# A change to a kernel

A Trainium2 kernel in raw Bass. Each change is traced through the code before it is run; then its result is given, and at the end why.

## The inputs

From the reference program:

~~~python
kernel_name = 'mk_cond_seq_d2_seqx_r4_c9cc2d'
~~~

The reference program's inputs, by name, type and shape:

~~~text
x: float32 [128, 64, 256]
itok_B_0_7: int32 [128]
itok_B_0_15: int32 [128]
L0_cond_Wi: float32 [8, 256, 1024]
L0_cond_bi: float32 [8, 1024]
L0_cond_Wo: float32 [8, 1024, 256]
L0_cond_bo: float32 [8, 256]
L0_cond_gamma: float32 [8, 256]
L0_cond_beta: float32 [8, 256]
L1_cond_down_W: float32 [64, 256]
L1_cond_down_b: float32 [64]
L1_cond_up_W: float32 [256, 64]
L1_cond_up_b: float32 [256]
L1_cond_expert_W: float32 [16, 64, 64]
L1_cond_expert_b: float32 [16, 64]
L1_cond_domain_emb: float32 [16, 64]
L1_cond_ln_gamma: float32 [256]
L1_cond_ln_beta: float32 [256]
~~~

## The kernel

This version passes the check below. Parts that the changes do not touch are left out, as marked.

~~~python
import concourse.bass as bass
from concourse import mybir
from contextlib import ExitStack
B, S, D = 128, 64, 256
E0, I = 8, 1024
# ... lines 6 to 13 stand in the diff
QC = WCH // 2
FIRST_CHUNKS = NCH
SLOTS_W = 4
XS, HS, WS = 8.0, 8.0, 512.0
# ... lines 18 to 30 stand in the diff
    ctx = ExitStack()
    with ctx:
        def sb(name, shape, dt=fp32):
            return ctx.enter_context(nc.sbuf_tensor(name, shape, dt))
        def pb(name, shape):
            return ctx.enter_context(nc.psum_tensor(name, shape, fp32))
        def sem(name):
            return ctx.enter_context(nc.semaphore(name))
        W = [sb(f"W{c}", [P, E0, 2, 2, QC], f16) for c in range(NCH)]
        w_flat = [w[:, :, :, :, :].rearrange("p e u r q -> p (e u r q)") for w in W]
        PLACE = 2 * WCH
        stage = sb("stage", [P, SLOTS_W, WCH])
        g_t = sb("g_t", [P, E0 * D])
        bi_c = sb("bi_c", [P, E0 * KI])
        gb_c = sb("gb_c", [P, E0 * 2 * KD])
# ... lines 46 to 53 left out
        sel = sb("sel", [P, SLOTS], f16)
        parts = sb("parts", [P, D], f16)
        bo_parts = sb("bo_parts", [P, D], f16)
        x_nat = sb("x_nat", [P, 2, D])
        x_T = sb("x_T", [P, 2, KD, P])
# ... lines 59 to 65 stand in the diff
        st1 = sb("st1", [P, 9])
# ... lines 67 to 73 stand in the diff
        a1 = sb("a1", [P, P])
        a1s = sb("a1s", [P, 2, P], f16)
        a1_own = a1s[:, :, :].rearrange("p n t -> p (n t)")
# ... lines 77 to 83 left out
        def early(c, *shape):
            n = shape[0] if len(shape) == 1 else shape[0] * shape[1]
            a = home(c, E0 - 1)[:, taken[c]:taken[c] + n]
            taken[c] += n
            return a if len(shape) == 1 else a.rearrange("p (a b) -> p a b", b=shape[1])
# ... lines 89 to 91 left out
        oh_all = early(3, 4, GROUP)
        sel9 = early(3, 4, GROUP)
        ones = early(3, P)
        rows9 = early(4, D)
        u_s = early(4, D)
# ... lines 97 to 103 stand in the diff
        rest = early(7, D)
        exb = early(6, E1)
        emb = early(6, E1)
# ... lines 107 to 113 stand in the diff
        cols = sb("cols", [P, 5])
        onehot = early(7, E0)
        two_pairs = early(7, E0)
        key = early(7, E0)
        count_i = early(7, E0).bitcast(i32)
        even_i = early(7, E0).bitcast(i32)
# ... lines 120 to 125 stand in the diff
        idx = sb("idx", [1, IDX_LEN], i32)
        p_h = [pb(f"p_h{n}", [P, KI, P]) for n in range(2)]
        p_o = pb("p_o", [P, 512])
        p_t = pb("p_t", [P, 512])
        p_d = pb("p_d", [P, 512])
        p_u = pb("p_u", [P, 512])
# ... lines 132 to 142 left out
        first_in = [sem(f"first_in{n}") for n in range(FIRST_CHUNKS)]
        w_in = [sem(f"w_in{n}") for n in range(SLOTS_W)]
# ... lines 145 to 147 left out
        CHUNK_READY, FIRST_READY, SRC_READY, TILE_READY, ALL_READY = 1, 2, 3, 4, 5
# ... lines 149 to 151 left out
        sort_step = sem("sort_step")
        pool_step = sem("pool_step")
        onehot_ready = sem("onehot_ready")
        counted = sem("counted")
# ... lines 156 to 162 stand in the diff
        turned = sem("turned")
        wt_ready = sem("wt_ready")
        embb_ready = sem("embb_ready")
# ... lines 166 to 179 left out
        w_hi = sem("w_hi")
        w_lo = sem("w_lo")
        xhi_done = sem("xhi_done")
        x_split = sem("x_split")
        bi_done = sem("bi_done")
        s1_half = sem("s1_half")
        gelu_half = sem("gelu_half")
        hhi_half = sem("hhi_half")
        hlo_half = sem("hlo_half")
# ... lines 189 to 192 left out
        rs1_done = sem("rs1_done")
        rs2_done = sem("rs2_done")
        z1_done = sem("z1_done")
# ... lines 196 to 201 stand in the diff
        a1_hi = sem("a1_hi")
        a1_lo = sem("a1_lo")
# ... lines 204 to 212 left out
        def need(eng, s, value):
            if isinstance(value, int) and value <= 0:
                return
            eng.wait_ge(s, value)
        def index(eng, at, top):
            return nc.values_load(idx[0:1, bass.ds(at, 1)], engines=[eng.engine], min_val=0, max_val=top,
                                  skip_runtime_bounds_check_because="the sorting clips every index")
        def indices(eng, at, count, top):
            return nc.values_load_multi_w_load_instructions(
                idx[0:1, bass.ds(at, count)], engines=[eng.engine], min_val=0, max_val=top,
                skip_runtime_bounds_check_because="the sorting clips every index")[1]
        HALF = [slice(0, A), slice(A, 2 * A)]
        def own(parts_n):
# ... lines 226 to 245 stand in the diff
        def w_loads(i, slot_n):
            if isinstance(i, int):
                return 16 * ((i - slot_n) // SLOTS_W + 1)
            return (i - slot_n) * (16 // SLOTS_W) + 16
# ... lines 250 to 256 stand in the diff
                sp.dma_start(ew[n][HALF[0], :, :], t["expert_W"][:, n * E1 // 2:(n + 1) * E1 // 2, :])\
                  .then_inc(expert_in, 16)
            for n in range(2):
                sp.dma_start(upT[HALF[n], :], t["up_W"]).then_inc(up_in, 16)
            for n in range(2):
                half = HALF[n]
# ... lines 263 to 271 stand in the diff
                    sp.dma_start(x_T[:, parity, :, S * n:S * n + S],
                                 t["xT"][bass.ds(b[n] * P, P), :].rearrange("p (k s) -> p k s", k=KD))\
                      .then_inc(xT_in[parity], 16)
            def load_natural(b, i, parity):
                need(sp, r1_done, i - 1)
                for n in range(2):
                    sp.dma_start(x_nat[S * n:S * n + S, parity, :], t["x"][bass.ds(b[n] * S, S), :])\
                      .then_inc(xnat_in[parity], 16)
            def load_later(j, expert, m, slot_n):
                if not isinstance(j, int) or j >= SLOTS_W:
                    sp.wait_ge(w_lo, j - (SLOTS_W - 1))
                sp.dma_start(stage[:, slot_n, :], t["w"][bass.ds((expert + m) * P, P), :]).then_inc(w_in[slot_n], 16)
            def first_chunk(place_n):
                return index(sp, IDX_CHUNK + place_n, CHUNKS - NCH)
            sp.wait_ge(idx_ready, CHUNK_READY)
            expert = first_chunk(0)
            for m in FIRST_ORDER:
                sp.dma_start(first_stage[m], t["w"][bass.ds((expert + m) * P, P), :]).then_inc(first_in[m], 16)
            sp.wait_ge(idx_ready, SRC_READY)
# ... lines 291 to 294 left out
            sp.dma_start(g_t[:, :], t["gamma"].partition_broadcast(P)).then_inc(g_in, 16)
            for dst, name in ((lng, "ln_gamma"), (lnb, "ln_beta")):
                sp.dma_start(dst[:, :], t[name].partition_broadcast(P)).then_inc(ln_in, 16)
            sp.wait_ge(idx_ready, ALL_READY)
            def step(i, parity, four, weights):
                if weights:
                    if weights[0] == 0:
# ... lines 302 to 317 stand in the diff
        @block.gpsimd
        def _(pool):
            pool.iota(cols[:, 0:1], [[0, 1]], base=0, channel_multiplier=1,
# ... lines 321 to 328 left out
            pool.memset(cols[:, 1:2], 1.0).then_inc(iota_ready, 1)
# ... lines 330 to 337 left out
            def link(ins):
                n_pool[0] += 1
                ins.then_inc(pool_step, 1)
                pool.wait_ge(pool_step, n_pool[0])
# ... lines 342 to 359 left out
            def split_rows(whole, left, half, dst):
                for n in range(PARTS):
                    high = half[:, n * D:n * D + D]
                    link(pool.tensor_copy(high, whole if n == 0 else left))
                    at = slice(GROUP * n, GROUP * n + GROUP)
                    link(pool.tensor_copy(dst[at, :], high[at, :]))
                    if n < PARTS - 1:
                        link(pool.tensor_tensor(left, whole if n == 0 else left, high, ALU.subtract))
            pool.wait_ge(b_ready, 1)
            split_rows(b_s[:, :], b_rest, b_16, bo_parts)
# ... lines 370 to 378 stand in the diff
                if exists(i - 5):
                    last = y[:, 1 - parity, :]
                    pool.wait_ge(z2_done, i - 4)
                    pool.wait_ge(hlo_half, 2 * min(i, TILES) - 1 if isinstance(i, int) else 2 * i - 1)
                    if isinstance(i, int) and i == 5:
                        pool.wait_ge(ln_in, 2 * 16)
                    pool.tensor_tensor(last, last, lng[:, :], ALU.mult).then_inc(zg_done, 1)
                    pool.wait_ge(zg_done, i - 4)
                    pool.tensor_tensor(last, last, lnb[:, :], ALU.add).then_inc(y_done, 1)
                if exists(i - 3):
# ... lines 389 to 396 stand in the diff
                if exists(i - 4):
                    pool.wait_ge(mv2_done, i - 3)
# ... lines 399 to 405 stand in the diff
                    need(pool, up_done, i - 3)
                    pool.tensor_copy(sel_tile[:, four, :].rearrange("p (n s) -> p n s", n=2),
                                     sel[:, bass.ds(2 * i, 2)].unsqueeze(2).to_broadcast([P, 2, S]))\
                        .then_inc(sel_done, 1)
                if exists(i + 1):
                    gather_bi(e_next, i + 1, 1 - parity)
                if isinstance(i, int) and i == 1:
                    pool.wait_ge(u_ready, 1)
                    pool.wait_ge(w_first, 1)
                    split_rows(u_s[:, :], rest[:, :], part_16, parts)
                    pool.sem_inc(parts_ready, 1)
            run(pool, step)
        @block.scalar
        def _(act):
            def high(out, place_n, staged):
                return nc.scalar.activation(W[out][:, bass.ds(place_n, 1), :, 0, :],
                                            staged.rearrange("p (a u q) -> p a u q", a=1, u=2), ACT.Copy, scale=WS)
            act.dma_start(exb[HALF[0], :], t["expert_b"]).then_inc(emb_in, 16)
            act.dma_start(emb[HALF[0], :], t["emb"]).then_inc(emb_in, 16)
# ... lines 425 to 427 left out
            act.dma_start(bi_c[:, :], t["bi"]).then_inc(cols_in, 16)
            act.dma_start(gb_c[:, :], t["gb"]).then_inc(cols_in, 16)
# ... lines 430 to 444 left out
            act.wait_ge(idx_ready, FIRST_READY)
# ... lines 446 to 457 left out
            for n, m in enumerate(FIRST_ORDER):
# ... lines 459 to 461 left out
                high(m, 0, first_stage[m]).then_inc(w_first_hi, 1)
            act.wait_ge(up_in, 2 * 16)
            nc.scalar.activation(ctab[:, E1:ENTRIES, 0, :], upT[:, :].unsqueeze(1).to_broadcast([P, 2, D]),
                                 ACT.Copy, scale=CS).then_inc(c_plain_hi, 1)
            copy_round(1, both)
            act.wait_ge(u_summed, 1)
            nc.scalar.copy(u_s[:, :], p_t[:, D:2 * D]).then_inc(u_ready, 1)
            def gelu(i, parity, half):
                if half == 0:
                    act.wait_ge(bi_done, i + 1)
# ... lines 472 to 491 stand in the diff
                    if isinstance(i, int) and i == 3:
                        act.wait_ge(adapter_in, 6 * 16)
                    nc.scalar.activation(a1[:, :], p_d[:, 0:P], ACT.Gelu, bias=downb[:, :]).then_inc(a1_done, 1)
                    act.wait_ge(a1_done, i - 2)
                    need(act, up_done, i - 3)
                    nc.scalar.activation(own(P), a1[:, :].rearrange("p (n s) -> p n s", n=2), ACT.Copy, scale=AS)\
# ... lines 498 to 503 stand in the diff
                    copy_round(2 + i, [p_t[:, :], p_d[:, :]])
                if exists(i - 2):
# ... lines 506 to 513 stand in the diff
            run(act, step, NCH)
        @block.vector
        def _(dve):
            n_sort = [0]
            def link(ins):
                n_sort[0] += 1
                ins.then_inc(sort_step, 1)
                dve.wait_ge(sort_step, n_sort[0])
# ... lines 522 to 524 left out
            def rows(a, n):
                return a.unsqueeze(1).to_broadcast([a.shape[0], n, a.shape[1]])
# ... lines 527 to 537 left out
            v.tensor_scalar(onehot[:, :], iota_e, cols[:, 3:4], None, ALU.is_equal).then_inc(onehot_ready, 1)
            dve.wait_ge(tok_in[1], 16)
            link(v.tensor_copy(tok[:, 1:2], tok_i[:, 1:2]))
            link(v.tensor_scalar(tmp[:, 2:3], tok[:, 1:2], -1.0, float(E1), ALU.max, ALU.min))
            link(v.tensor_scalar(tmp[:, 0:1], tmp[:, 2:3], 0.0, float(E1 + 1), ALU.is_lt, ALU.mult))
            link(v.tensor_scalar(tmp[:, 1:2], tmp[:, 2:3], float(E1), None, ALU.is_ge))
            link(v.tensor_tensor(tmp[:, 3:4], tmp[:, 2:3], tmp[:, 0:1], ALU.add))
# ... lines 545 to 551 stand in the diff
            link(v.tensor_tensor(ahead[:, :, :], rows(key[:, :], E0), wide(key[:, :]), ALU.is_gt))
            link(v.tensor_reduce(place[:, :], ahead[:, :, :], AX.X, ALU.add))
# ... lines 554 to 568 stand in the diff
            sp_idx = idx[:, IDX_SP:IDX_PE].rearrange("a (t r) -> a t r", r=6)
            src = p_t[0:1, 0:SLOTS].rearrange("a (t n) -> a t n", n=2)
            v.tensor_copy(sp_idx[:, 0:TILES, 0:2], src).then_inc(idx_ready, 1)
            v.tensor_copy(sp_idx[:, 0:TILES - 2, 2:4], src[:, 2:TILES, :]).then_inc(idx_ready, 1)
            iota_d = rows(iota_g[:, 0:ENTRIES], PARTS)
            v.tensor_scalar(oh_all[:, 0:PARTS, 0:ENTRIES], iota_d, tmp[:, 2:3], AS * CS, ALU.is_equal,
                            ALU.mult)\
                .then_inc(cols_ready, 1)
            v.tensor_scalar(oh_all[:, 0:PARTS, ENTRIES:ENTRIES + E0], rows(onehot[:, :], PARTS), AS * CS, None,
                            ALU.mult).then_inc(cols_ready, 1)
            dve.wait_ge(tile_rows, 1)
            pe_idx = idx[:, IDX_PE:IDX_PE + 4 * STEPS].rearrange("a (t r) -> a t r", r=4)
            v.tensor_copy(pe_idx[:, 4:TILES + 4, 2:4], p_d[0:1, 0:SLOTS].rearrange("a (t n) -> a t n", n=2))\
                .then_inc(sort_step, 1)
            by_tile = p_d[0:1, SLOTS:3 * SLOTS].rearrange("a (r t n) -> a r t n", r=2, n=2)
# ... lines 584 to 594 stand in the diff
                                       ALU.mult, ALU.subtract).then_inc(x_split, 1)
            def low(out, place_n, staged):
                return v.scalar_tensor_tensor(W[out][:, bass.ds(place_n, 1), :, 1, :],
                                              staged.rearrange("p (a u q) -> p a u q", a=1, u=2),
                                              WS, W[out][:, bass.ds(place_n, 1), :, 0, :], ALU.mult, ALU.subtract)
            def low_round(r, banks):
                for n in range(2):
                    dve.wait_ge(c_hi, 2 * r + n + 1)
                    e = slice(4 * r + n, 4 * r + n + 3, 2)
                    v.scalar_tensor_tensor(ctab[:, e, 1, :], banks[n].rearrange("p (a d) -> p a d", d=D), CS,
                                           ctab[:, e, 0, :], ALU.mult, ALU.subtract).then_inc(c_copied, 1)
            both = [ph_flat[1][:, 0:WCH], ph_flat[1][:, WCH:2 * WCH]]
            for n, m in enumerate(FIRST_ORDER):
# ... lines 608 to 610 left out
                low(m, 0, first_stage[m]).then_inc(w_first, 1)
                if n == 3:
                    low_round(0, both)
            dve.wait_ge(c_plain_hi, 1)
# ... lines 615 to 632 stand in the diff
                if exists(i - 2):
                    dve.wait_ge(s2_done, i - 1)
                    dve.wait_ge(xnat_in[parity], loads(i - 2, parity, 2))
                    v.scalar_tensor_tensor(r1[:, :], p_o[:, 0:D], 1.0 / (HS * WS), x_nat[:, parity, :],
                                           ALU.mult, ALU.add).then_inc(r1_done, 1)
# ... lines 638 to 640 left out
                if exists(i - 4):
                    dve.wait_ge(up_done, i - 3)
                    dve.wait_ge(yg_done, i - 3)
                    v.scalar_tensor_tensor(yg[:, parity, :], p_u[:, 0:D], 1.0 / (AS * CS), yg[:, parity, :],
                                           ALU.mult, ALU.add).then_inc(r2_done, 1)
                if exists(i - 2):
                    v.bn_aggr(mv[:, 0, :], st1[:, :]).then_inc(mv1_done, 1)
                if exists(i - 4):
                    dve.wait_ge(r2_done, i - 3)
                    v.bn_stats(st2[:, 0:6], yg[:, parity, :]).then_inc(st2_done, 1)
                    dve.wait_ge(st2_done, i - 3)
                if exists(i - 3):
                    dve.wait_ge(a1_hi, i - 2)
                    v.scalar_tensor_tensor(own(S), a1[S:P, :].rearrange("p (n s) -> p n s", n=2), AS, own(S),
                                           ALU.mult, ALU.subtract).then_inc(a1_lo, 1)
# ... lines 656 to 667 left out
                if exists(i - 4):
                    dve.wait_ge(rs2_done, i - 3)
                    if not isinstance(i, int) or i >= 6:
# ... lines 671 to 679 stand in the diff
                    low_round(2 + i, [p_t[:, :], p_d[:, :]])
            run(dve, step, NCH)
        @block.tensor
        def _(pe):
            mm = nc.tensor.matmul
            UP_AT, DOWN_AT, TR_AT = 0, 2, 4
            PLACE_TOP, DOMAIN_TOP = (E0 - 1) * PLACE, (ENTRIES - 1) * 2 * D
            pe.wait_ge(onehot_ready, 1)
            pe.wait_ge(iota_ready, 7)
            mm(p_u[:, 0:E0], ones[:, :], onehot[:, :], start=True, stop=True).then_inc(counted, 1)
            mm(p_o[:, 0:E0], below[:, :], onehot[:, :], start=True, stop=True).then_inc(counted, 1)
            pe.wait_ge(expert_in, 2 * 16)
            pe.wait_ge(ident_ready, 1)
            for j in range(E1 // 2):
                two = ew[j // 4][HALF[0], 2 * (j % 4):2 * (j % 4) + 2, :].rearrange("p e o -> p (e o)")
                ins = nc.tensor.transpose(ph_flat[1][:, j * A:j * A + A], two, ident[HALF[0], 0:A])
            ins.then_inc(turned, 1)
# ... lines 697 to 701 left out
            mm(p_t[0:1, 0:SLOTS], cols[:, 0:1], at_slot[:, :], start=True, stop=True).then_inc(src_row, 1)
            def c_tables(r, banks):
                for j in range(2 * r, 2 * r + 2):
                    for n in range(2):
                        both = wt[j // 4][HALF[n], 2 * (j % 4):2 * (j % 4) + 2, :].rearrange("p a b -> p (a b)")
# ... lines 707 to 721 stand in the diff
            c_tables(0, both)
            pe.wait_ge(embb_ready, 1)
# ... lines 724 to 731 left out
            def first_weights(place_reg, c, k):
                chunk, at = w_flat[k * 2 + c // 4], c % 4 // 2 * WCH + c % 2 * P
                return chunk[:, bass.ds(place_reg + at, P)], chunk[:, bass.ds(place_reg + (at + QC), P)]
# ... lines 735 to 761 stand in the diff
                    if isinstance(i, int) and i == 3:
                        pe.wait_ge(adapter_in, 6 * 16)
                    for k in range(KD):
                        ins = mm(p_d[:, 0:P], downT[:, k, :, :], yT[:, k, :], start=(k == 0), stop=(k == KD - 1))
                    ins.then_inc(down_done, 1)
                def up():
# ... lines 768 to 774 left out
                    for n in range(2):
                        for part in range(2):
                            ins = mm(p_u[:, 0:D], a1s[:, n, :], up_weights(n, part), start=False,
                                     stop=(n == 1 and part == 1))
                    ins.then_inc(up_done, 1)
                def transpose():
                    pe.wait_ge(z1_done, i - 1)
                    for k in range(KD):
                        ins = nc.tensor.transpose(p_t[:, k * P:k * P + P], z1[:, k * P:k * P + P], ident[:, :])
                    ins.then_inc(tr_done, 1)
                def up_weights(n, part):
                    return ctab_flat[:, bass.ds(domains[n] + part * D, D)]
# ... lines 787 to 792 stand in the diff
                    if isinstance(i, int) and i == 1:
                        pe.wait_ge(c_copied, 4)
                for c in range(KI):
                    if exists(i):
                        if isinstance(i, int) and i == 0 and c in (0, 4):
# ... lines 798 to 804 stand in the diff
                        if c in (2, 4):
                            second_addresses(there, range(2 * c - 4, 2 * c))
# ... lines 807 to 813 left out
                if isinstance(i, int) and i == 0:
                    pe.wait_ge(u_ready, 1)
                    pe.wait_ge(idx_ready, TILE_READY)
                    c_tables(2, [p_t[:, :], p_d[:, :]])
                if isinstance(i, int) and i == 1:
                    pe.wait_ge(c_copied, 6)
                    c_tables(3, [p_t[:, :], p_d[:, :]])
                if isinstance(i, int) and i == 2:
                    pe.wait_ge(c_copied, 8)
                if exists(i - 1):
# ... lines 824 to 830 stand in the diff
                    need(pe, r1_done, i - 1)
                    pe.wait_ge(sel_done, i)
                    if isinstance(i, int) and i == 1:
                        pe.wait_ge(bo_ready, 1)
                    mm(p_o[:, 0:D], sel_tile[:, (four + 3) % 4, :], bo_parts[:, :], start=True, stop=False)
                for j in range(KI):
                    if j == TR_AT and exists(i - 2):
                        transpose()
# ... lines 839 to 845 stand in the diff
            run(pe, step)
def kernel(x, itok_B_0_7, itok_B_0_15, L0_cond_Wi, L0_cond_bi, L0_cond_Wo, L0_cond_bo, L0_cond_gamma,
# ... lines 848 to 888 left out
~~~

## The check

Each version is built for the chip and then run in the instruction-level simulator with its race detector on. The run must end, and the outputs must be finite and agree with the reference within bounds. A version can fail by a data race, a semaphore race, a deadlock, NaN or inf, wrong values, a read of memory that it has not written, or a refusal by the build. The simulator fills memory that was never written with NaN and refuses most reads of bytes that still belong to an earlier tile.

## Change 1, to the kernel above

~~~diff
--- before.py
+++ after.py
@@ -6,8 +6,10 @@
 E1, A = 16, 64
 P = 128
 KD, KI = D // P, I // P
-TILES = B // 2 + E0 // 2
+TILES = B // 2
 SLOTS = 2 * TILES
+MIXED = E0 // 2
+PURE = TILES - MIXED
 ENTRIES = E1 + 2
 WCH, NCH = 512, 8
 CHUNKS = E0 * NCH
@@ -18,13 +20,16 @@
 AS, CS = 8.0, 512.0
 EPS0, EPS1 = 1e-12, 1e-5
 LEAD = NCH
+EARLY = 2
 STEPS = TILES + 5
 GROUP, PARTS = 32, 3
 IDX_SP = 0
 IDX_PE = IDX_SP + 6 * STEPS
 IDX_EXP = IDX_PE + 4 * STEPS + 3
 IDX_CHUNK = IDX_EXP + TILES + 2
-IDX_LEN = IDX_CHUNK + E0
+IDX_MIX = IDX_CHUNK + E0
+IDX_MIX_EXP = IDX_MIX + 2 * MIXED
+IDX_LEN = IDX_MIX_EXP + 2 * MIXED
 def build(nc, t):
     fp32, f16, i32 = mybir.dt.float32, mybir.dt.float16, mybir.dt.int32
     ALU, ACT, AX = mybir.AluOpType, mybir.ActivationFunctionType, mybir.AxisListType
@@ -59,7 +64,7 @@
         x_hi = sb("x_hi", [P, 2, KD, P], f16)
         x_lo = sb("x_lo", [P, 2, KD, P], f16)
         r1 = sb("r1", [P, D])
-        bi_tile = sb("bi_tile", [P, 2, KI])
+        bi_tile = sb("bi_tile", [P, 2, 2, KI])
         h = sb("h", [P, KI, P])
         h_hi = sb("h_hi", [P, 2, KI, P], f16)
         h_lo = sb("h_lo", [P, 2, KI, P], f16)
@@ -67,7 +72,7 @@
         mv = sb("mv", [P, 2, 2])
         rs = sb("rs", [P, 2])
         z1 = sb("z1", [P, D])
-        gb_tile = sb("gb_tile", [P, 2 * KD])
+        gb_tile = sb("gb_tile", [P, 2, 2 * KD])
         yT = sb("yT", [P, KD, P])
         sel_tile = sb("sel_tile", [P, 4, P], f16)
         yg = sb("yg", [P, 2, D])
@@ -97,7 +102,6 @@
         below = early(5, P)
         iota_r = early(5, SLOTS)
         at_slot = early(5, SLOTS)
-        before = early(6, SLOTS)
         ahead = early(6, E0, E0)
         cube = early(6, E0, E0)
         iota_g = early(6, GROUP)
@@ -107,7 +111,6 @@
         part_16 = home(0, E0 - 2).bitcast(f16)
         bo_rows, b_s, b_rest = y[0:E0, 0, :], z1, yT[:, :, :].rearrange("p k t -> p (k t)")
         b_16 = h_lo[:, 0, :, :].rearrange("p c q -> p (c q)")
-        row, empty = early(6, SLOTS)[0:1], early(7, SLOTS)[0:1]
         tok_i = sb("tok_i", [P, 2], i32)
         tok = sb("tok", [P, 2])
         tmp = sb("tmp", [P, 4])
@@ -120,6 +123,10 @@
         place = early(7, E0)
         first = early(7, E0)
         where = early(7, E0)
+        excess = early(7, E0)
+        behind = early(7, E0)
+        left_over = early(7, E0)
+        all_pairs = early(7, 1)
         placed = early(7, E0)
         ord_f = early(7, E0)[0:1]
         slot = sb("slot", [P, 1])
@@ -156,7 +163,6 @@
         slots_ready = sem("slots_ready")
         src_row = sem("src_row")
         tile_rows = sem("tile_rows")
-        dst_rows = sem("dst_rows")
         sel_rows = sem("sel_rows")
         cols_ready = sem("cols_ready")
         idx_ready = sem("idx_ready")
@@ -196,6 +202,7 @@
         tr_done = sem("tr_done")
         gb_done = sem("gb_done")
         yT_done = sem("yT_done")
+        yg_half = sem("yg_half")
         yg_done = sem("yg_done")
         down_done = sem("down_done")
         a1_done = sem("a1_done")
@@ -226,20 +233,33 @@
             return a1_own[P - parts_n:P, :].rearrange("p (b s) -> p b s", s=S)[:, 0:4:3, :]
         def exists(i):
             return not isinstance(i, int) or 0 <= i < TILES
-        def run(eng, step, unroll=4, ahead=0):
+        def run(eng, step, unroll=4, ahead=EARLY):
             lead, mid = LEAD - ahead, CHUNKS - FIRST_CHUNKS - ahead
             for i in range(lead):
                 j = i + ahead
                 step(i, i % 2, i % 4, (j % NCH, (j + FIRST_CHUNKS) // NCH, j % SLOTS_W))
-            tail = mid + (TILES - 2 - mid) // 4 * 4
-            for begin, end, weights, times in ((lead, mid, True, unroll), (mid, tail, False, 4)):
-                with eng.Fori(0, (end - begin) // times) as n:
-                    i = eng.snap(n * times + begin)
-                    for q in range(times):
-                        step(i + q, q % 2, (begin + q) % 4,
-                             (q, n + (FIRST_CHUNKS + LEAD) // NCH, (LEAD + q) % SLOTS_W) if weights else False)
-            for i in range(tail, STEPS):
+            with eng.Fori(0, (mid - lead) // unroll) as n:
+                i = eng.snap(n * unroll + lead)
+                for q in range(unroll):
+                    step(i + q, q % 2, (lead + q) % 4, (q, n + (FIRST_CHUNKS + LEAD) // NCH, (LEAD + q) % SLOTS_W))
+            for i in range(mid, STEPS):
                 step(i, i % 2, i % 4, False)
+        def chunks(i, weights):
+            if isinstance(i, int) and i < EARLY:
+                return [(2 * i + q, (2 * i + q, 1, 2 * i + q)) for q in range(2)]
+            return [(i + EARLY, weights)] if weights else []
+        def mixed(i):
+            return isinstance(i, int) and PURE <= i < TILES
+        def tokens(i):
+            return [(n, HALF[n]) for n in range(2)] if mixed(i) else [(0, slice(0, P))]
+        def h_parts(i, parity):
+            if not mixed(i):
+                return h_hi[:, parity, :, :], h_lo[:, parity, :, :]
+            if parity:
+                return h_hi, h_lo
+            flat = stage[:, :, :].rearrange("p a b -> p (a b)").bitcast(f16)
+            return [flat[:, u * 2 * KI * P:(u + 1) * 2 * KI * P].rearrange("p (n c q) -> p n c q", n=2, c=KI)
+                    for u in range(2)]
         def loads(i, parity, each):
             n = 16 * each
             return ((i - parity) // 2 + 1) * n if isinstance(i, int) else (i - parity) * (n // 2) + n
@@ -250,7 +270,7 @@
         FIRST_ORDER = (0, 2, 1, 3, 4, 5, 6, 7)
         @block.sync
         def _(sp):
-            AHEAD = 2
+            AHEAD = EARLY + 2
             for n in range(2):
                 sp.dma_start(tok_i[:, n:n + 1], t[f"itok{n}"].rearrange("(p a) -> p a", a=1)).then_inc(tok_in[n], 16)
             for n in range(2):
@@ -263,9 +283,6 @@
                 for k in range(KD):
                     sp.dma_start(downT[:, k, n, :], t["down_W"][k * P:k * P + P, :]).then_inc(adapter_in, 16)
                 sp.dma_start(downb[half, :], t["down_b"].rearrange("(p a) -> p a", a=1)).then_inc(adapter_in, 16)
-            def inside(b):
-                return [nc.s_assert_within(r, 0, B - 1, skip_runtime_bounds_check_because="the sorting clips every index")
-                        for r in b]
             def load_turned(b, i, parity):
                 need(sp, x_split, i - 1)
                 for n in range(2):
@@ -302,16 +319,16 @@
                         expert[0] = first_chunk(weights[1])
                     load_later(i + AHEAD, expert[0], weights[0], weights[2])
                 if exists(i + 2) or exists(i - 5):
-                    b = indices(sp, 6 * i + IDX_SP, 6, SLOTS - 1)
+                    b = indices(sp, 6 * i + IDX_SP, 6, B - 1)
                 if exists(i + 2):
-                    load_turned(inside(b[2:4]), i + 2, parity)
+                    load_turned(b[2:4], i + 2, parity)
                 if exists(i - 5):
                     sp.wait_ge(y_done, i - 4)
                     for n in range(2):
                         sp.dma_start(t["out"][bass.ds(b[4 + n] * S, S), :], y[S * n:S * n + S, 1 - parity, :])\
                           .then_inc(y_out[1 - parity], 16)
                 if exists(i):
-                    load_natural(inside(b[0:2]), i, parity)
+                    load_natural(b[0:2], i, parity)
             run(sp, step, NCH, AHEAD)
             for n in range(2):
                 sp.wait_ge(y_out[n], 16 * TILES)
@@ -370,9 +387,13 @@
             pool.sem_inc(bo_ready, 1)
             pool.wait_ge(idx_ready, TILE_READY)
             pool.wait_ge(cols_in, 2 * 16)
+            def experts(i, e):
+                return indices(pool, IDX_MIX_EXP + 2 * (i - PURE), 2, E0 - 1) if mixed(i) else [e]
             def gather_bi(e, i, parity):
                 need(pool, gelu_half, 2 * i - 2)
-                pool.tensor_copy(bi_tile[:, parity, :], bi_c[:, bass.ds(e * KI, KI)]).then_inc(bi_done, 1)
+                for n, e_n in enumerate(experts(i, e)):
+                    ins = pool.tensor_copy(bi_tile[:, parity, n, :], bi_c[:, bass.ds(e_n * KI, KI)])
+                ins.then_inc(bi_done, 1)
             gather_bi(index(pool, IDX_EXP, E0 - 1), 0, 0)
             def step(i, parity, four, weights):
                 e_third, e_before, _, _, e_next = indices(pool, i + (IDX_EXP - 3), 5, E0 - 1)
@@ -389,8 +410,17 @@
                     if isinstance(i, int) and i == 3:
                         pool.wait_ge(g_in, 16)
                     pool.wait_ge(z1_done, i - 2)
-                    pool.tensor_tensor(yg[:, 1 - parity, :], z1[:, :], g_t[:, bass.ds(e_third * D, D)], ALU.mult)\
-                        .then_inc(yg_done, 1)
+                    if mixed(i - 3):
+                        first_e, second_e = experts(i - 3, e_third)
+                        pool.tensor_tensor(yg[HALF[0], 1 - parity, :], z1[HALF[0], :],
+                                           g_t[HALF[0], bass.ds(first_e * D, D)], ALU.mult).then_inc(yg_half, 1)
+                        pool.wait_ge(yg_half, i - 2 - PURE)
+                        pool.tensor_tensor(yg[HALF[1], 1 - parity, :], z1[HALF[1], :],
+                                           g_t[HALF[1], bass.ds(second_e * D, D)], ALU.mult).then_inc(yg_done, 1)
+                        pool.wait_ge(yg_done, i - 2)
+                    else:
+                        pool.tensor_tensor(yg[:, 1 - parity, :], z1[:, :], g_t[:, bass.ds(e_third * D, D)], ALU.mult)\
+                            .then_inc(yg_done, 1)
                 if exists(i - 2):
                     pool.wait_ge(mv1_done, i - 1)
                     pool.tensor_tensor(rs[:, 0:1], mv[:, 0, 1:2], neg_half[:, 0:1], ALU.pow).then_inc(rs1_done, 1)
@@ -399,7 +429,9 @@
                     pool.tensor_tensor(rs[:, 1:2], mv[:, 1, 1:2], neg_half[:, 0:1], ALU.pow).then_inc(rs2_done, 1)
                 if exists(i - 2):
                     need(pool, yT_done, i - 2)
-                    pool.tensor_copy(gb_tile[:, :], gb_c[:, bass.ds(e_before * 2 * KD, 2 * KD)]).then_inc(gb_done, 1)
+                    for n, e_n in enumerate(experts(i - 2, e_before)):
+                        ins = pool.tensor_copy(gb_tile[:, n, :], gb_c[:, bass.ds(e_n * 2 * KD, 2 * KD)])
+                    ins.then_inc(gb_done, 1)
                 if exists(i):
                     if isinstance(i, int) and i == 0:
                         pool.wait_ge(sel_ready, 1)
@@ -472,20 +504,24 @@
                 act.wait_ge(s1_half, 2 * i + (half + 1))
                 need(act, hlo_half, 2 * i + (half - 1))
                 for c in range(half * KI // 2, (half + 1) * KI // 2):
-                    ins = nc.scalar.activation(h[:, c, :], p_h[parity][:, c, :], ACT.Gelu,
-                                               bias=bi_tile[:, parity, c:c + 1], scale=1.0 / (XS * WS))
+                    for n, mine in tokens(i):
+                        ins = nc.scalar.activation(h[:, c, mine], p_h[parity][:, c, mine], ACT.Gelu,
+                                                   bias=bi_tile[:, parity, n, c:c + 1], scale=1.0 / (XS * WS))
                 ins.then_inc(gelu_half, 1)
             def high_h(i, parity, half):
                 cols_h = slice(half * KI // 2, (half + 1) * KI // 2)
                 act.wait_ge(gelu_half, 2 * i + (half + 1))
-                nc.scalar.activation(h_hi[:, parity, cols_h, :], h[:, cols_h, :], ACT.Copy, scale=HS)\
-                    .then_inc(hhi_half, 1)
+                hi, _ = h_parts(i, parity)
+                for n, mine in tokens(i):
+                    out = hi[:, n, cols_h, mine] if mixed(i) else hi[:, cols_h, :]
+                    ins = nc.scalar.activation(out, h[:, cols_h, mine], ACT.Copy, scale=HS)
+                ins.then_inc(hhi_half, 1)
             def step(i, parity, four, weights):
                 if exists(i + 1):
                     high_x(i + 1, 1 - parity)
-                if weights:
-                    act.wait_ge(w_in[weights[2]], w_loads(i, weights[2]))
-                    high(weights[0], weights[1], stage[:, weights[2], :]).then_inc(w_hi, 1)
+                for j, (m, place_n, slot_n) in chunks(i, weights):
+                    act.wait_ge(w_in[slot_n], w_loads(j, slot_n))
+                    high(m, place_n, stage[:, slot_n, :]).then_inc(w_hi, 1)
                 if exists(i - 3):
                     act.wait_ge(down_done, i - 2)
                     need(act, a1_lo, i - 3)
@@ -498,6 +534,8 @@
                         .then_inc(a1_hi, 1)
                 if exists(i):
                     gelu(i, parity, 0)
+                    if isinstance(i, int) and i == PURE:
+                        act.wait_ge(w_lo, CHUNKS - FIRST_CHUNKS)
                     high_h(i, parity, 0)
                     gelu(i, parity, 1)
                 if isinstance(i, int) and i < 2:
@@ -506,8 +544,11 @@
                     act.wait_ge(tr_done, i - 1)
                     act.wait_ge(gb_done, i - 1)
                     for k in range(KD):
-                        ins = nc.scalar.activation(yT[:, k, :], p_t[:, k * P:k * P + P], ACT.Identity,
-                                                   bias=gb_tile[:, KD + k:KD + k + 1], scale=gb_tile[:, k:k + 1])
+                        turned_z = p_t[:, k * P:k * P + P]
+                        for n, mine in tokens(i - 2):
+                            ins = nc.scalar.activation(yT[:, k, mine], turned_z[:, mine], ACT.Identity,
+                                                       bias=gb_tile[:, n, KD + k:KD + k + 1],
+                                                       scale=gb_tile[:, n, k:k + 1])
                     ins.then_inc(yT_done, 1)
                 if exists(i):
                     high_h(i, parity, 1)
@@ -545,7 +586,7 @@
             link(v.tensor_tensor(tmp[:, 2:3], tmp[:, 3:4], tmp[:, 1:2], ALU.add))
             link(v.tensor_scalar(cols[:, 2:3], tmp[:, 2:3], 2.0 * D, None, ALU.mult))
             dve.wait_ge(counted, 1)
-            link(v.tensor_scalar(count_i[:, :], p_u[:, 0:E0], 1.0, None, ALU.add))
+            link(v.tensor_copy(count_i[:, :], p_u[:, 0:E0]))
             link(v.tensor_scalar(even_i[:, :], count_i[:, :], 2 * B - 2, None, ALU.bitwise_and))
             link(v.tensor_copy(two_pairs[:, :], even_i[:, :]))
             link(v.scalar_tensor_tensor(key[:, :], two_pairs[:, :], float(E0), iota_e, ALU.mult, ALU.subtract))
@@ -554,15 +595,23 @@
             link(v.tensor_tensor(cube[0:1, :, :], rows(place[0:1, :], E0), wide(iota_e[0:1, :]), ALU.is_equal))
             link(v.tensor_tensor(cube[0:1, :, :], cube[0:1, :, :], rows(iota_e[0:1, :], E0), ALU.mult))
             link(v.tensor_reduce(ord_f[:, :], cube[0:1, :, :], AX.X, ALU.add))
-            v.tensor_scalar(idx[:, IDX_CHUNK:IDX_LEN], ord_f[:, :], float(NCH), None, ALU.mult).then_inc(idx_ready, 1)
+            v.tensor_scalar(idx[:, IDX_CHUNK:IDX_MIX], ord_f[:, :], float(NCH), None, ALU.mult).then_inc(idx_ready, 1)
             link(v.tensor_tensor(cube[:, :, :], ahead[:, :, :], rows(two_pairs[:, :], E0), ALU.mult))
             link(v.tensor_reduce(first[:, :], cube[:, :, :], AX.X, ALU.add))
+            link(v.scalar_tensor_tensor(excess[:, :], two_pairs[:, :], -2.0, p_u[:, 0:E0], ALU.mult, ALU.add))
+            link(v.tensor_tensor(cube[:, :, :], ahead[:, :, :], rows(excess[:, :], E0), ALU.mult))
+            link(v.tensor_reduce(behind[:, :], cube[:, :, :], AX.X, ALU.add))
+            link(v.tensor_reduce(all_pairs[:, :], two_pairs[:, :], AX.X, ALU.add))
+            link(v.scalar_tensor_tensor(behind[:, :], behind[:, :], all_pairs[:, 0:1], two_pairs[:, :], ALU.add,
+                                        ALU.subtract))
             dve.wait_ge(counted, 2)
+            link(v.tensor_tensor(left_over[:, :], p_o[:, 0:E0], two_pairs[:, :], ALU.is_ge))
+            link(v.tensor_tensor(left_over[:, :], left_over[:, :], behind[:, :], ALU.mult))
             link(v.tensor_tensor(where[:, :], first[:, :], p_o[:, 0:E0], ALU.add))
+            link(v.tensor_tensor(where[:, :], where[:, :], left_over[:, :], ALU.add))
             link(v.tensor_tensor(where[:, :], where[:, :], onehot[:, :], ALU.mult))
             link(v.tensor_reduce(slot[:, :], where[:, :], AX.X, ALU.add))
             v.tensor_scalar(at_slot[:, :], iota_r[:, :], slot[:, :], None, ALU.is_equal).then_inc(slots_ready, 1)
-            v.tensor_scalar(before[:, :], iota_r[:, :], slot[:, :], None, ALU.is_gt).then_inc(cols_ready, 1)
             link(v.scalar_tensor_tensor(placed[:, :], place[:, :], float(PLACE), onehot[:, :], ALU.mult, ALU.mult))
             v.tensor_reduce(cols[:, 4:5], placed[:, :], AX.X, ALU.add).then_inc(cols_ready, 1)
             dve.wait_ge(src_row, 1)
@@ -584,11 +633,16 @@
             v.tensor_copy(idx[:, IDX_EXP:IDX_EXP + TILES], by_tile[:, 0, :, 0]).then_inc(sort_step, 1)
             for n in range(2):
                 v.tensor_copy(pe_idx[:, n:TILES + n, 1 - n], by_tile[:, 1, :, 0]).then_inc(sort_step, 1)
-            n_sort[0] += 4
+            for at, r in ((IDX_MIX, 2), (IDX_MIX_EXP, 1)):
+                v.tensor_copy(idx[:, at:at + 2 * MIXED], p_d[0:1, r * SLOTS + 2 * PURE:(r + 1) * SLOTS])\
+                    .then_inc(sort_step, 1)
+            n_sort[0] += 6
             dve.wait_ge(sort_step, n_sort[0])
             dve.sem_inc(idx_ready, 1)
             dve.wait_ge(sel_rows, 1)
             v.tensor_copy(sel[:, :], p_o[:, 0:SLOTS]).then_inc(sel_ready, 1)
+            dve.wait_ge(idx_ready, FIRST_READY)
+            v.tensor_copy(sp_idx[:, 5:TILES + 5, 4:6], sp_idx[:, 0:TILES, 0:2]).then_inc(idx_ready, 1)
             def low_x(i, parity):
                 dve.wait_ge(xhi_done, i + 1)
                 v.scalar_tensor_tensor(x_lo[:, parity, :, :], x_T[:, parity, :, :], XS, x_hi[:, parity, :, :],
@@ -615,18 +669,18 @@
             v.scalar_tensor_tensor(ctab[:, E1:ENTRIES, 1, :], rows(upT[:, :], 2), CS, ctab[:, E1:ENTRIES, 0, :],
                                    ALU.mult, ALU.subtract).then_inc(c_plain, 1)
             low_round(1, both)
-            dve.wait_ge(dst_rows, 1)
-            link(v.tensor_tensor(row, iota_r[0:1, :], p_u[0:1, SLOTS:2 * SLOTS], ALU.subtract))
-            link(v.tensor_scalar(empty, p_u[0:1, 0:SLOTS], -1.0, 1.0, ALU.mult, ALU.add))
-            link(v.scalar_tensor_tensor(row, row, float(B), empty, ALU.add, ALU.mult))
-            v.tensor_tensor(sp_idx[:, 5:TILES + 5, 4:6], row.rearrange("a (t n) -> a t n", n=2),
-                            p_u[0:1, 2 * SLOTS:3 * SLOTS].rearrange("a (t n) -> a t n", n=2), ALU.add)\
-                .then_inc(idx_ready, 1)
             def split_h(i, parity, half):
                 cols_h = slice(half * KI // 2, (half + 1) * KI // 2)
                 dve.wait_ge(hhi_half, 2 * i + (half + 1))
-                v.scalar_tensor_tensor(h_lo[:, parity, cols_h, :], h[:, cols_h, :], HS, h_hi[:, parity, cols_h, :],
-                                       ALU.mult, ALU.subtract).then_inc(hlo_half, 1)
+                hi, lo = h_parts(i, parity)
+                for n, mine in tokens(i):
+                    at = (slice(None), n, cols_h, mine) if mixed(i) else (slice(None), cols_h, slice(None))
+                    ins = v.scalar_tensor_tensor(lo[at], h[:, cols_h, mine], HS, hi[at], ALU.mult, ALU.subtract)
+                ins.then_inc(hlo_half, 1)
+            def clear_others(i, parity):
+                for part in h_parts(i, parity):
+                    for n in range(2):
+                        v.memset(part[:, n, :, HALF[1 - n]], 0.0)
             def step(i, parity, four, weights):
                 if isinstance(i, int) and i == 0:
                     dve.wait_ge(bo_ready, 1)
@@ -671,9 +725,11 @@
                         dve.wait_ge(y_out[parity], loads(i - 6, parity, 2))
                     v.tensor_scalar(y[:, parity, :], yg[:, parity, :], mv[:, 1, 0:1], rs[:, 1:2],
                                     ALU.subtract, ALU.mult).then_inc(z2_done, 1)
-                if weights:
-                    dve.wait_ge(w_hi, i + 1)
-                    low(weights[0], weights[1], stage[:, weights[2], :]).then_inc(w_lo, 1)
+                for j, (m, place_n, slot_n) in chunks(i, weights):
+                    dve.wait_ge(w_hi, j + 1)
+                    low(m, place_n, stage[:, slot_n, :]).then_inc(w_lo, 1)
+                if isinstance(i, int) and PURE <= i < PURE + 2:
+                    clear_others(i, parity)
                 if exists(i):
                     split_h(i, parity, 0)
                 if isinstance(i, int) and i < 2:
@@ -707,15 +763,12 @@
                         ins = mm(banks[n][:, (j % 2) * D:(j % 2) * D + D], both, upT[HALF[n], :], start=True, stop=True)
                         if j == 2 * r + 1:
                             ins.then_inc(c_round, 1)
-            pe.wait_ge(cols_ready, 4)
+            pe.wait_ge(cols_ready, 3)
             for n, c in enumerate((2, 3, 4)):
                 ins = mm(p_d[0:1, n * SLOTS:n * SLOTS + SLOTS], cols[:, c:c + 1], at_slot[:, :], start=True, stop=True)
             ins.then_inc(tile_rows, 1)
             mm(p_o[:, 0:SLOTS], oh_all.rearrange("p a b -> p (a b)"), at_slot[:, :], start=True, stop=True)\
                 .then_inc(sel_rows, 1)
-            mm(p_u[0:1, 0:SLOTS], cols[:, 1:2], at_slot[:, :], start=True, stop=True)
-            mm(p_u[0:1, SLOTS:2 * SLOTS], cols[:, 1:2], before[:, :], start=True, stop=True)
-            mm(p_u[0:1, 2 * SLOTS:3 * SLOTS], cols[:, 0:1], at_slot[:, :], start=True, stop=True).then_inc(dst_rows, 1)
             pe.wait_ge(wt_ready, 2)
             pe.wait_ge(up_in, 2 * 16)
             both = [ph_flat[1][:, 0:WCH], ph_flat[1][:, WCH:2 * WCH]]
@@ -735,27 +788,35 @@
             def second_weights(place_reg, j):
                 chunk, at = w_flat[NCH // 2 + j // 2], j % 2 * WCH
                 return chunk[:, bass.ds(place_reg + at, D)], chunk[:, bass.ds(place_reg + (at + D), D)]
-            def first_addresses(place_reg, cs):
-                for k in range(KD):
-                    for c in cs:
-                        for part in first_weights(place_reg, c, k):
-                            pe.lower_ap(part, for_matmul_weights=True)
-            def second_addresses(place_reg, js):
-                for j in js:
-                    for part in second_weights(place_reg, j):
-                        pe.lower_ap(part)
-            def first_product(parity, place_reg, c):
-                for k in range(KD):
-                    hi, lo = first_weights(place_reg, c, k)
-                    mm(p_h[parity][:, c, :], hi, x_hi[:, parity, k, :], start=(k == 0), stop=False)
-                    mm(p_h[parity][:, c, :], hi, x_lo[:, parity, k, :], start=False, stop=False)
-                    ins = mm(p_h[parity][:, c, :], lo, x_hi[:, parity, k, :], start=False, stop=(k == KD - 1))
+            def first_addresses(places, cs):
+                if len(places) == 1:
+                    for k in range(KD):
+                        for c in cs:
+                            for part in first_weights(places[0], c, k):
+                                pe.lower_ap(part, for_matmul_weights=True)
+            def second_addresses(places, js):
+                if len(places) == 1:
+                    for j in js:
+                        for part in second_weights(places[0], j):
+                            pe.lower_ap(part)
+            def first_product(i, parity, places, c):
+                for n, mine in tokens(i):
+                    for k in range(KD):
+                        hi, lo = first_weights(places[n], c, k)
+                        out = p_h[parity][:, c, mine]
+                        mm(out, hi, x_hi[:, parity, k, mine], start=(k == 0), stop=False)
+                        mm(out, hi, x_lo[:, parity, k, mine], start=False, stop=False)
+                        ins = mm(out, lo, x_hi[:, parity, k, mine], start=False, stop=(k == KD - 1))
                 return ins
-            def second_product(parity, place_reg, j):
-                hi, lo = second_weights(place_reg, j)
-                mm(p_o[:, 0:D], h_hi[:, parity, j, :], hi, start=False, stop=False)
-                mm(p_o[:, 0:D], h_hi[:, parity, j, :], lo, start=False, stop=False)
-                return mm(p_o[:, 0:D], h_lo[:, parity, j, :], hi, start=False, stop=(j == KI - 1))
+            def second_product(i, parity, places, j):
+                h_high, h_low = h_parts(i, parity)
+                for n, place_n in enumerate(places):
+                    at = (slice(None), n, j, slice(None)) if mixed(i) else (slice(None), j, slice(None))
+                    hi, lo = second_weights(place_n, j)
+                    mm(p_o[:, 0:D], h_high[at], hi, start=False, stop=False)
+                    mm(p_o[:, 0:D], h_high[at], lo, start=False, stop=False)
+                    ins = mm(p_o[:, 0:D], h_low[at], hi, start=False, stop=(j == KI - 1 and n == len(places) - 1))
+                return ins
             def step(i, parity, four, weights):
                 def down():
                     pe.wait_ge(yT_done, i - 2)
@@ -787,6 +848,9 @@
                 there, here, *domains = [
                     nc.s_assert_within(r, 0, top, skip_runtime_bounds_check_because="the sorting clips every index")
                     for r, top in zip(indices(pe, 4 * i + IDX_PE, 4, DOMAIN_TOP), 2 * [PLACE_TOP] + 2 * [DOMAIN_TOP])]
+                def places(tile, place_reg):
+                    return indices(pe, IDX_MIX + 2 * (tile - PURE), 2, PLACE_TOP) if mixed(tile) else [place_reg]
+                here, there = places(i, here), places(i - 1, there)
                 if exists(i):
                     first_addresses(here, range(2))
                     pe.wait_ge(x_split, i + 1)
@@ -798,7 +862,7 @@
                             pe.wait_ge(w_first, c // 2 + 2)
                         if c in (1, 3, 5):
                             first_addresses(here, range(c + 1, c + 3))
-                        ins = first_product(parity, here, c)
+                        ins = first_product(i, parity, here, c)
                         if c % (KI // 2) == KI // 2 - 1:
                             ins.then_inc(s1_half, 1)
                     if exists(i - 1):
@@ -824,7 +888,7 @@
                     if isinstance(i, int) and i == 1:
                         pe.wait_ge(w_first, FIRST_CHUNKS)
                     elif weights:
-                        pe.wait_ge(w_lo, i - 1)
+                        pe.wait_ge(w_lo, i + EARLY)
                     else:
                         pe.wait_ge(w_lo, CHUNKS - FIRST_CHUNKS)
                     pe.wait_ge(hlo_half, 2 * i - 1)
@@ -839,7 +903,7 @@
                     if exists(i - 1):
                         if j == KI // 2:
                             pe.wait_ge(hlo_half, 2 * i)
-                        ins = second_product(1 - parity, there, j)
+                        ins = second_product(i - 1, 1 - parity, there, j)
                         if j == KI - 1:
                             ins.then_inc(s2_done, 1)
             pe.wait_ge(idx_ready, TILE_READY)
~~~

### Trace

1. The hunks, in order.
- Constants: TILES 68 -> 64, SLOTS 136 -> 128, MIXED = 4, PURE = 60, EARLY = 2, STEPS = 69; `idx` gains IDX_MIX and IDX_MIX_EXP.
- `bi_tile` and `gb_tile` gain a dimension of 2; `before`, `row`, `empty` go; `excess`, `behind`, `left_over`, `all_pairs` come; semaphore `dst_rows` goes, `yg_half` comes.
- `run` takes ahead=EARLY and has one Fori; `chunks`, `mixed`, `tokens`, `h_parts` are new.
- Sync: AHEAD 2 -> 4, bound B - 1, `inside` removed.
- Pool: bi, gb and gamma gathers per half for mixed tiles.
- Scalar: per-half gelu, high_h and yT; chunks two steps early; a `w_lo` wait at step 60.
- Vector: new slot sorting, two more index copies, output indices by copy, `clear_others`, chunks early.
- Tensor: `cols_ready` 4 -> 3, three p_u matmuls removed, products per half, `w_lo` wait i + EARLY.

2. Index layout. IDX_PE = 6*69 = 414, IDX_EXP = 414 + 276 + 3 = 693, IDX_CHUNK = 759, IDX_MIX = 767, IDX_MIX_EXP = 775, IDX_LEN = 783. The chunk copy writes 759:767, eight values. The mixed copies read `p_d[0:1, r * SLOTS + 2 * PURE:(r + 1) * SLOTS]`, 8 elements each, into 767:775 (r=2, places) and 775:783 (r=1, experts). Matching p_d column order: cols 2, 3, 4 are domain, expert, place; `by_tile` also takes r=0 for experts and r=1 for places. Three rows of 128 are 384 columns, one bank. Closed.

3. Sorting. Is a slot unique? Even counts fill pairs from `first`; a token whose rank is at least `two_pairs` is the odd one and gets first + rank + behind. `behind` = sum over experts ahead of (count - 2*two_pairs) + all_pairs - own. With excess = count - 2*pairs = odd - pairs, the sum is odd_ahead - first; the slot is first + pairs + odd_ahead - first + all_pairs - pairs = all_pairs + odd_ahead. Leftovers are at most 8 and even in number, thus in slots 120 and above. Tiles 60 to 63 cover them. Closed.

4. Ready counts. `cols_ready` loses the `before` increment: two from oh_all and one from cols[:,4:5], so 3. `idx_ready`: chunk, two sp copies, sem_inc, final copy = 5 = ALL_READY. The final copy reads sp_idx[:,0:64,0:2] after `dve.wait_ge(idx_ready, FIRST_READY)`, and its writer was the second increment. Closed.

5. Chunk schedule on scalar and vector. lead = 8 - 2 = 6, mid = 64 - 8 - 2 = 54, six trips of 8. Step 0 takes j = 0, 1; step 1 takes 2, 3; step 2 takes j = 4 with weights (4, 1, 0). At trip 0, q = 0: i = 6, j = 8, weights (0, 2, 0). Last i = 53, j = 55. That is 56 chunks. Tensor waits w_lo >= i + 2, which step i - 1 yields (j = i + 1). Closed.

6. Chunk schedule on sync: ahead = 4, so lead = 8 - 4 = 4, mid = 64 - 8 - 4 = 52, six trips of 8. Step 0 loads j = 4 into slot 0 and waits `w_lo` >= 1, which vector step 0 gives. Trip 0, q = 0: i = 4, j = 8, m = 0, place 2, slot 0, wait w_lo >= 5. Correct for the weights. The preload of chunks 0 to 3 is in lines left out.

7. The same sync loop now starts at i = 4 with i a register. Is the store part guarded? `if exists(i + 2) or exists(i - 5):` and `if exists(i - 5):` use `return not isinstance(i, int) or 0 <= i < TILES`, True for any register. For i = 4 the tile is -1. Before the change AHEAD was 2, lead 6, and the first register trip had i - 5 = 1, a real tile. Now trip 0, q = 0 emits a store for a tile that does not exist.

8. What that store does at run time. `sp.wait_ge(y_done, i - 4)` waits for 0 and passes at once. Then for n = 0, 1 a DMA goes from `y[S * n:S * n + S, 1 - parity, :]`, that is y[:,1,:], to `t["out"][bass.ds(b[4 + n] * S, S), :]`. b[4], b[5] are sp_idx[4, 4:6]; the copy writes only `sp_idx[:, 5:TILES + 5, 4:6]`, so no printed line gives them a tile's index. Whether `idx` was cleared before is left out; at step 0 the passing version loads the same kind of entries without using them.

9. Who orders the source? y[:,1,:] gets tile 1 at vector step 5 (`v.tensor_scalar(y[:, parity, :], ...)`), and its guard is `if not isinstance(i, int) or i >= 6` before `dve.wait_ge(y_out[parity], ...)`. At step 5 there is no wait, since no store was meant to be outstanding. Sync issues the spurious DMA after w_lo >= 5 and x_split >= 3, around vector steps 2 to 4, and nothing makes vector step 5 wait for its completion. So a DMA read of y[:,1,:] and a vector write of it are unordered. The Trainium skill's DMA page gives completion only through the full semaphore count.

10. Who orders the destination? If the two unwritten entries were cleared, both DMAs write out rows 0:64, with no wait between them, and the Trainium skill says two DMAs through the same queue are not ordered. The later true store of those rows has no wait on the spurious ones either.

11. Semaphore effect. y_out[1] receives 32 extra. Vector step 7 waits y_out[1] >= loads(1, 1, 2) = 32, which the spurious pair alone meets, so tile 3's y may overwrite y[:,1,:] before tile 1's store has read it. The final wait 16*64 = 1024 is short by the same 32 for parity 1. The reuse of y becomes unordered as well.

12. Other engines: lead = 6, so exists(i - 5) first meets a register at i = 6. Only sync is hit. At its end mid = 52 and exists(i + 2) stays below 64.

13. Mixed h in `stage`: 4*512 fp32 = 4096 f16, two parts of 2*8*128 = 2048 each. Scalar waits w_lo >= 56 at step 60, vector has done its own chunk reads by step 53. `clear_others` at 61 clears h_hi[:,1] after s2_done >= 60, which ends tile 59's product. Halves written and cleared are disjoint. Closed.

14. Mixed gamma: yg_half counts 1 to 4 as i - 2 - PURE for i = 63 to 66. Both operands start at partition 0 or 64 alike. Closed. `early(7, ...)` gains 25 columns and loses 136. Closed.

15. Ranking. The spurious store at sync step 4 is certain on every schedule. Its plainest consequence is unordered access to y[:,1,:] against vector step 5, and two unordered DMA writes to `out` if the index entries are cleared. If y[:,1,:] or the entries hold unwritten bytes, a refused or out-of-bounds access would come in its place, but the aliases and the clearing are in left-out lines. The forecast is a data race.

Verdict before the run: it fails with a data race (chance of passing: 5 in 100).

### Result

The version read memory that it had not written, or went out of bounds.

~~~text
RuntimeError: Attempt to read data for sbuf tensor y (id: 48) accessed memory that's uninitialized
~~~

## Trying a fix

Steps 7 and 8 found this: tensor y in the message is the source of the store sync emits at i = 4. A repair can keep `exists(i - 5)` from meeting a register below 5. Peeling one more sync trip does so and keeps AHEAD; other engines start at 6.

~~~diff
--- before.py
+++ after.py
@@ -236,4 +236,6 @@
         def run(eng, step, unroll=4, ahead=EARLY):
             lead, mid = LEAD - ahead, CHUNKS - FIRST_CHUNKS - ahead
+            if lead < 5:
+                lead += NCH
             for i in range(lead):
                 j = i + ahead
@@ -242,5 +244,6 @@
                 i = eng.snap(n * unroll + lead)
                 for q in range(unroll):
-                    step(i + q, q % 2, (lead + q) % 4, (q, n + (FIRST_CHUNKS + LEAD) // NCH, (LEAD + q) % SLOTS_W))
+                    step(i + q, q % 2, (lead + q) % 4,
+                         (q, n + (FIRST_CHUNKS + lead + ahead) // NCH, (LEAD + q) % SLOTS_W))
             for i in range(mid, STEPS):
                 step(i, i % 2, i % 4, False)
~~~

Sync's lead becomes 12, so step 4 is static and emits no store. Its loop makes (52 - 12) / 8 = 5 trips, starting at j = 16 with chunk 0, place 3 and slot 0. The other engines keep lead 6 and place offset 2. The risks are eight more unrolled sync steps and a fault in the mixed tiles 60 to 63, which the early stop may have hidden. Their waits and index counts agree, so passing is likely. Chance of passing: 84 in 100.

The patched version passed the check.

The run confirms that sync's early stores were the fault and that tiles 60 to 63 and their waits also pass on this input; the patched version was not run on a chip. The patch cures: the store for tile -1 is no longer emitted. It adds no wait, keeps `AHEAD`, and gives up only a shorter unrolled lead. The other engines meet their first register at 6, so no second place needs it.

## Why change 1 failed

The rule: a guard that is always true for a register is right only if the range it tests for holds at every index of the loop, the first one included. Before the change lead was 6, so the first register trip stored tile 1.

A chip could be harmed too, by the code's own counts in step 11: the waits on `y_out[1]` can pass before true stores have completed. Bytes of no tile would also be sent to wherever two index entries that no printed line sets point. Not run.

The trace in hindsight. Steps 7 and 8 found the cause. Step 15 went wrong by putting the race first and leaving the unwritten read as an alternative that hung on left-out lines. Step 9 had already placed the DMA "around vector steps 2 to 4", before vector step 5, the first printed writer of y[:,1,:]. It drew from this only that the two accesses were unordered, and did not ask what the bytes held at the time of the read.

The printed code points to the answer. `bo_rows` aliases `y[0:E0, 0, :]`, the other half, and only 8 partitions of it. Sync reaches its step 4 once step 3's `need(sp, r1_done, i - 1)` sees 2, which vector step 3 gives. Ahead of the store, step 4 itself waits for `w_lo` >= 5, which vector step 2 gives, and for `x_split` >= 5, which the tensor engine's step 4 also needs before it gives the `s2_done` of 4 that vector step 5 waits for. So none of these waits holds the store back until the first write.

The extra count in step 11 is a real second effect of the same store, and it is gone from the patched version with that store. Step 9 has one wait wrong: `load_turned(b[2:4], i + 2, parity)` at i = 4 waits for `x_split` >= 5, not 3, which does not alter its conclusion.

To carry over. When a change moves the start or the end of a register loop, put its first and its last index into every guard that is always true for a register, and look for stages whose tile number would be negative or past the last tile. For each such access, ask first whether its source has been written at all, and only then whether it races.
